# A change to a kernel

A Trainium2 kernel in raw Bass. Each change is traced through the code before it is run; then its result is given, and at the end why.

## The inputs

From the reference program:

~~~python
kernel_name = 'mk_seq_postln_d2_jaxref_r8_2be78f'
~~~

The reference program's inputs, by name, type and shape:

~~~text
L0_attn_x: float32 [1, 1024, 512]
L0_attn_A_log: float32 [512, 16]
L0_attn_D: float32 [512]
L0_attn_x_proj_w: float32 [48, 512]
L0_attn_dt_proj_w: float32 [512, 16]
L0_attn_dt_proj_b: float32 [512]
L0_ffn_W_gate: float16 [1792, 512]
L0_ffn_W_up: float16 [1792, 512]
L0_ffn_W_down: float16 [512, 1792]
L1_attn_wq: float32 [512, 512]
L1_attn_wk: float32 [512, 512]
L1_attn_wv: float32 [512, 512]
L1_attn_wo: float32 [512, 512]
L1_ffn_gate_qweight: int32 [64, 1376]
L1_ffn_gate_scales: float16 [4, 1376]
L1_ffn_gate_zeros: int32 [4, 172]
L1_ffn_up_qweight: int32 [64, 1376]
L1_ffn_up_scales: float16 [4, 1376]
L1_ffn_up_zeros: int32 [4, 172]
L1_ffn_down_qweight: int32 [172, 512]
L1_ffn_down_scales: float16 [11, 512]
L1_ffn_down_zeros: int32 [11, 64]
~~~

## The kernel

This version passes the check below. Parts that the changes do not touch are left out, as marked.

~~~python
import concourse.bass as bass
from concourse import mybir
from contextlib import ExitStack
P = 128
T = 1024
TT = T // P
D = 512
DC = D // P
NS = 16
DTR = 16
F0 = 1792
M0 = F0 // P
F1 = 1376
M1 = (F1 + P - 1) // P
TAIL = F1 - (M1 - 1) * P
NH = 32
HD = D // NH
NP = NH // 2
GH = 4
NG = NH // GH
HALF = 512
EPS = 1e-5
WS = 256.0
# ... lines 24 to 29 stand in the diff
    def __init__(self, eng, sem):
        self.eng, self.sem, self.at = eng, sem, 0
    def done(self, ins):
        ins.then_inc(self.sem, 1)
        self.at = self.at + 1
        self.eng.wait_ge(self.sem, self.at)
    def loop(self, i, per):
        self.base = self.at
        self.at = self.base + i * per
    def end(self, passes, per):
        self.at = self.base + passes * per
def build(nc, x_fm, a_log, d_skip, xw, dtw, wg0, wu0, wd0, wq, wk, wv, wo,
          w1_q, w1_s, w1_z, ident, fold, mask, cos, sin, shifts, out):
    f32, f16, bf16, i32, u8 = mybir.dt.float32, mybir.dt.float16, mybir.dt.bfloat16, mybir.dt.int32, mybir.dt.uint8
# ... lines 44 to 46 left out
    ds = bass.ds
    ctx = ExitStack()
    with ctx:
        arena = ctx.enter_context(nc.sbuf_tensor("arena", [P, 200 * 256], f32))
        def view(kb, cols, dt):
            size = 4 if dt in (f32, i32) else 2
            a = int(kb * 256)
            return arena[:, a:a + cols * size // 4].bitcast(dt) if dt != f32 else arena[:, a:a + cols]
        def small(name, shape, dt=f32):
            return ctx.enter_context(nc.sbuf_tensor(name, shape, dt))
        def sem(name):
            return ctx.enter_context(nc.semaphore(name))
        ps = ctx.enter_context(nc.psum_tensor("ps", [P, 8, HALF], f32))
# ... lines 60 to 72 stand in the diff
        dt_in = view(146, T, f32)
        e_, log_e, small_e = view(150, T, f32), view(194, T, f32), view(198, T, f16)
        wg0_sb = view(158, DC * F0, f16).rearrange("p (c m) -> p c m", c=DC)
        wu0_sb = view(172, DC * F0, f16).rearrange("p (c m) -> p c m", c=DC)
        wd0_sb = view(186, M0 * D, f16).rearrange("p (m d) -> p m d", m=M0)
        xtok = view(16, TT * D, f32).rearrange("p (i d) -> p i d", i=TT)
        xh = view(32, DC * T, f16).rearrange("p (c t) -> p c t", c=DC)
        xl = view(40, DC * T, f16).rearrange("p (c t) -> p c t", c=DC)
        hh = view(48, M0 * T, f16).rearrange("p (m t) -> p m t", m=M0)
        hl = view(76, M0 * T, f16).rearrange("p (m t) -> p m t", m=M0)
        sg = view(104, 2 * T, f32).rearrange("p (b t) -> p b t", b=2)
        h32 = view(112, 2 * T, f32).rearrange("p (b t) -> p b t", b=2)
        wraw = view(0, 2 * DC * D, f32).rearrange("p (b c d) -> p b c d", b=2, c=DC)
        wsp = view(120, 4 * 2 * DC * D, f16).rearrange("p (w s c d) -> p w s c d", w=4, s=2, c=DC)
        ident_sb = small("ident_sb", [P, P])
        fold_sb = small("fold_sb", [P, 2 * NS])
        alog_sb = small("alog_sb", [P, DC, NS])
        negA = small("negA", [P, DC, NS])
        dskip_sb = small("dskip_sb", [P, DC])
        series_sb = small("series_sb", [P, 1])
        square_sb = small("square_sb", [P, 1])
        xw_sb = small("xw_sb", [P, DC, 2 * NS + DTR])
        dtw_sb = small("dtw_sb", [2 * NS + DTR + 1, D])
# ... lines 96 to 101 left out
        tok_stack = view(0, 2 * NH * 64, f16).rearrange("p (w h d) -> p w h d", w=2, h=NH)
        rot_a = view(188, 2 * D, f32).rearrange("p (w h d) -> p w h d", w=2, h=NH)
        rot_b = view(192, 2 * D, f32).rearrange("p (w h d) -> p w h d", w=2, h=NH)
        q_st = view(48, NP * T, f16).rearrange("p (r t) -> p r t", r=NP)
        k_st = view(80, NP * T, f16).rearrange("p (r t) -> p r t", r=NP)
# ... lines 107 to 109 left out
        v_ring = [view(kb, TT * GH * 32, f32).rearrange("p (i a d) -> p i a d", i=TT, a=GH) for kb in (172, 176)]
        k_pad = [view(kb, GH * T, f16).rearrange("p (a t) -> p a t", a=GH) for kb in (112, 120)]
# ... lines 112 to 129 left out
        ld_tab, tables_made = sem("ld_tab"), sem("tables_made")
        q_proj, k_proj, v_proj = sem("q_proj"), sem("k_proj"), sem("v_proj")
        roped, rope_summed, stack_high, stack_low, stacks_set = (
            sem("roped"), sem("rope_summed"), sem("stack_high"), sem("stack_low"), sem("stacks_set"))
        q_turned, k_turned, q_kept, k_kept, v_kept = (
            sem("q_turned"), sem("k_turned"), sem("q_kept"), sem("k_kept"), sem("v_kept"))
        pads_zeroed, v_ones = sem("pads_zeroed"), sem("v_ones")
        k_first = [sem(f"k_first{i}") for i in range(TT)]
        k_padded = [[sem(f"k_padded{slot}_{half}") for half in range(2)] for slot in range(2)]
        v_ringed, ring_full, ring_read = sem("v_ringed"), sem("ring_full"), sem("ring_read")
        m_joined, m_negated, m_rows, r_made = sem("m_joined"), sem("m_negated"), sem("m_rows"), sem("r_made")
        st_full, exp_done, pv_step, o_kept = sem("st_full"), sem("exp_done"), sem("pv_step"), sem("o_kept")
        o_turned, oh_done, ol_done = sem("o_turned"), sem("oh_done"), sem("ol_done")
# ... lines 143 to 186 left out
        def group_order(side):
# ... lines 188 to 200 left out
            while main or side:
# ... lines 202 to 211 left out
                if s <= m + SIDE_FIRST:
                    step = side.pop(0)
                    cols = sum(x[2] for x in SEARCH[step[2]][2]) if step[0] == "search" else 0
                    pe_at = s + (cols * col if cols else 0.45)
                    dve.append(max(dve[-1], pe_at) + (0.4 if step[0] == "out" else 0.0) + 0.07 + (cols or HALF) * 1.04e-3)
                else:
                    step, cost, after = main.pop(0)
                    pe_at = m + cost
                    if after:
                        act.append(max(act[-1], pe_at) + after)
                        exps_of[step[1]] = act[-1]
                        if step[1] == TT // 2 - 1:
                            padded = pe_at + 3.0
                        if step[:2] == ("keys", 0) and step[2][-1] == GH - 1:
                            act[-1] += 0.9
                            kept = act[-1] + 0.2
                order.append(step)
            return order
        NB = 2 * DC + DC
        w_words = [view(kb, NB * P, i32) for kb in (156, 162)]
        w_scales = [view(kb, NB * P, f16) for kb in (168, 171)]
        w_zeros = [view(kb, NB * P // PACK, i32) for kb in (174, 175)]
        w_nib = view(182, NB * P, i32)
        w_full = view(80, NB * P, f32)
        z_nib = view(196, NB * P // 2, f16).bitcast(u8)
        o_half = view(198, D, f16)
        gu = [view(kb, 2 * 2 * DC * P, f16).rearrange("p (s b n) -> p s b n", s=2, b=2 * DC) for kb in (56, 60)]
        wd1 = view(124, 2 * M1 * D, f16).rearrange("p (s m d) -> p s m d", s=2, m=M1)
        h1h = view(102, M1 * T, f16).rearrange("p (m t) -> p m t", m=M1)
        h1l = view(32, M1 * T, f16).rearrange("p (m t) -> p m t", m=M1)
        sg1 = view(0, 2 * T, f32).rearrange("p (b t) -> p b t", b=2)
        h132 = view(8, 2 * T, f32).rearrange("p (b t) -> p b t", b=2)
        shift_sb = small("shift_sb", [P, 1], i32)
        ld_shift = sem("ld_shift")
        ld_w1 = [sem("ld_w1_0"), sem("ld_w1_1")]
        w1_nib, w1_full, w1_scaled, w1_high, w1_low = (
            sem("w1_nib"), sem("w1_full"), sem("w1_scaled"), sem("w1_high"), sem("w1_low"))
        gate1_done, up1_done, silu1_done, h1_done, h1h_done, h1l_done = (
            sem("gate1_done"), sem("up1_done"), sem("silu1_done"), sem("h1_done"), sem("h1h_done"), sem("h1l_done"))
        out_stored = [sem("out_stored0"), sem("out_stored1")]
        ld_xw, ld_small, ld_w0 = sem("ld_xw"), sem("ld_small"), sem("ld_w0")
        ld_x = [sem(f"ld_x{c}") for c in range(DC)]
        ld_wraw = [sem(f"ld_wraw{w}") for w in range(4)]
# ... lines 255 to 261 stand in the diff
        ln_in, ln_taken, var_done, sdev_done, x_normed = sem("ln_in"), sem("ln_taken"), sem("var_done"), sem("sdev_done"), sem("x_normed")
        x_turned, xh_done, xl_done = sem("x_turned"), sem("xh_done"), sem("xl_done")
        gate_done, up_done, silu_done, h_done, hh_done, hl_done = (
            sem("gate_done"), sem("up_done"), sem("silu_done"), sem("h_done"), sem("hh_done"), sem("hl_done"))
        w_high, w_low = sem("w_high"), sem("w_low")
        dve_own, act_own = sem("dve_own"), sem("act_own")
        block = ctx.enter_context(nc.Block())
        @block.sync
        def _(sp):
            sp.dma_start(xw_sb[:], xw.rearrange("(c p) r -> p c r", p=P)).then_inc(ld_xw, 16)
            for c in range(DC):
                sp.dma_start(xT[:, c, :], x_fm[c * P:(c + 1) * P, :]).then_inc(ld_x[c], 16)
            for dst, src in ((fold_sb[:], fold), (dtw_sb[2 * NS:, :], dtw), (dskip_sb[:], d_skip),
# ... lines 275 to 280 stand in the diff
            sp.wait_ge(ln_in, TT)
            for w, src in enumerate((wq, wk, wv, wo)):
                if w >= 2:
                    sp.wait_ge(w_low, w - 1)
                sp.dma_start(wraw[:, w % 2], src.rearrange("(c p) d -> p c d", p=P)).then_inc(ld_wraw[w], 16)
            for dst, src in ((cos_sb[:], cos.rearrange("(i p) d -> p i d", p=P)),
                             (sin_sb[:], sin.rearrange("(i p) d -> p i d", p=P)), (mask_sb[:], mask)):
                sp.dma_start(dst, src).then_inc(ld_tab, 16)
            def pad_keys(g, slot, half):
                at = slice(half * HALF, (half + 1) * HALF)
                for b in range(2):
                    sp.dma_start(k_pad[slot][64 * b:64 * b + 64, b::2, at],
                                 k_st[64 * b:64 * b + 64, ds(2 * g, 2), at]).then_inc(k_padded[slot][half], 16)
            def put_rows(g, use):
                sp.wait_ge(ring_read, use)
                for b in range(2):
                    for r in range(2):
                        sp.dma_start(q_st[64 * b + 48:64 * b + 49, ds(2 * g + r, 1), :],
                                     m_row[2 * r + b:2 * r + b + 1, :].unsqueeze(1)).then_inc(m_rows, 16)
            sp.wait_ge(pads_zeroed, 1)
            for i in range(TT):
                sp.wait_ge(k_kept, i + 1)
                at = slice(i * P, (i + 1) * P)
                for b in range(2):
                    sp.dma_start(k_pad[0][64 * b:64 * b + 64, b::2, at],
                                 k_st[64 * b:64 * b + 64, 0:2, at]).then_inc(k_first[i], 16)
            sp.wait_ge(pads_zeroed, 2)
            for half in range(2):
                pad_keys(1, 1, half)
            sp.wait_ge(q_kept, TT)
            put_rows(0, turned_at(side_steps(False, 0, True)))
            def sync_body(g, slot, first=False, ahead=True):
                if ahead:
                    sp.wait_ge(st_full, EXPS * g + TT // 2 * GH)
                    pad_keys(g + 2, slot, 0)
                put_rows(g + 1, ring_base(g) + turned_at(side_steps(not first, LEAD, ahead)))
                if ahead:
                    sp.wait_ge(st_full, EXPS * (g + 1))
                    pad_keys(g + 2, slot, 1)
            sync_body(0, 0, first=True)
            with sp.Fori(0, 2) as k:
# ... lines 322 to 325 left out
            sp.dma_start(shift_sb[:], shifts).then_inc(ld_shift, 16)
            def load_tile(m, slot):
                sp.dma_start(w_words[slot][:], w1_q[ds(m, 1)].rearrange("m r n -> (m r) n")).then_inc(ld_w1[slot], 16)
                sp.dma_start(w_scales[slot][:], w1_s[ds(m, 1), :].broadcast_to([P, NB * P])).then_inc(ld_w1[slot], 16)
                sp.dma_start(w_zeros[slot][:], w1_z[ds(m, 1), :].broadcast_to([P, NB * P // PACK])).then_inc(ld_w1[slot], 16)
            sp.wait_ge(v_ringed, NG)
            sp.wait_ge(pv_step, (NG - 1) * TT)
            load_tile(0, 0)
            load_tile(1, 1)
            with sp.Fori(1, M1 // 2) as k:
                for u in range(2):
                    sp.wait_ge(w1_nib, 2 * k + u - 1)
                    sp.wait_ge(w1_scaled, 2 * k + u - 1)
                    load_tile(2 * k + u, u)
            sp.wait_ge(w1_nib, M1 - 2)
            sp.wait_ge(w1_scaled, M1 - 2)
            load_tile(M1 - 1, 0)
            for t in range(TT):
                sp.wait_ge(x_normed, 3 * TT + t + 1)
                sp.dma_start(out[0, t * P:(t + 1) * P, :], xn[:, t % 2, :]).then_inc(out_stored[t % 2], 16)
            for u in range(2):
                sp.wait_ge(out_stored[u], 16 * TT // 2)
        @block.tensor
        def _(pe):
            pe.wait_ge(ld_xw, 16)
            for c in range(DC):
                pe.wait_ge(ld_x[c], 16)
                for h in range(2):
                    last = nc.tensor.matmul(banks(6 + h, 1)[0:2 * NS + DTR, :], xw_sb[:, c, :],
                                            xT[:, c, h * HALF:(h + 1) * HALF], start=(c == 0), stop=(c == DC - 1))
            last.then_inc(xp_done, 1)
            def dt_linear(c):
                for h in range(2):
# ... lines 359 to 411 stand in the diff
            def norm_stage(ln, make, turn=True, straight=False, between=None):
                def produce(t, u, first):
                    if not first:
                        pe.wait_ge(ln_taken if ln else x_normed, TT * max(ln - 1, 0) + t + 1 - len(LN_BANKS[ln]))
                    make(t, LN_BANKS[ln][t % 4] if ln == 0 else u).then_inc(ln_in, 1)
                def turn_tile(t, u, first):
                    pe.wait_ge(x_normed, TT * ln + t + 1)
                    if not first:
                        pe.wait_ge(xl_done, TT * ln + t - 1)
                    for c in range(DC):
                        last = nc.tensor.transpose(ps[:, 2 + u, c * P:(c + 1) * P], xn[:, u, c * P:(c + 1) * P], ident_sb[:])
                    last.then_inc(x_turned, 1)
# ... lines 424 to 429 left out
                if not straight:
                    with pe.Fori(2, TT // 2) as k:
# ... lines 432 to 440 left out
            def turn_residual(t, u):
                for c in range(DC):
                    last = nc.tensor.transpose(ps[:, u, c * P:(c + 1) * P], xT[:, c, t * P:(t + 1) * P], ident_sb[:])
                return last
            pe.wait_ge(y_taken, DC)
            def project(w, src_h, src_l, t, bank, signal):
                for c in range(DC):
                    for part, s in ((src_h, 0), (src_l, 0), (src_h, 1)):
                        last = nc.tensor.matmul(banks(bank, 1), part[:, c, ds(t * P, P)], wsp[:, w, s, c, :],
                                                start=(c == 0 and part is src_h and s == 0), stop=(c == DC - 1 and s == 1))
                return last.then_inc(signal, 1) if signal is not None else last
# ... lines 452 to 456 left out
            def gate_up0(m, u, halves=(0, 1), first=False):
                for w, bank, free, signal in ((wg0_sb, 4 - 4 * u, silu_done, gate_done), (wu0_sb, 6 - 4 * u, h_done, up_done)):
                    if not first:
                        pe.wait_ge(free, m - 1)
                    elif halves == (0,):
                        pe.wait_ge(x_normed, bank + 1)
                    for c in range(DC):
                        for part in (xh, xl):
                            for h in halves:
                                last = nc.tensor.matmul(banks(bank + h, 1), w[:, c, ds(m * P, P)],
                                                        part[:, c, h * HALF:(h + 1) * HALF],
                                                        start=(c == 0 and part is xh), stop=(c == DC - 1 and part is xl))
                    if halves != (0,):
                        last.then_inc(signal, 1)
# ... lines 471 to 481 left out
            def down0(t, u):
                for m in range(M0):
                    if isinstance(t, int) and t == 0 and m == M0 - 1:
                        pe.wait_ge(hl_done, M0)
                    for part in (hh, hl):
                        last = nc.tensor.matmul(banks(u, 1), part[:, m, ds(t * P, P)], wd0_sb[:, m, :],
# ... lines 488 to 495 left out
            def turn_stack(w, t):
                pe.wait_ge(stack_low, 2 * t + w + 1)
                for r in range(NP):
                    last = nc.tensor.transpose(turned[:, r * P:(r + 1) * P],
# ... lines 500 to 506 left out
            def search(g, slot, k, use, n):
                i, _, slices = SEARCH[k]
                bank = ring_slot(use, n)
                for a, key, w, col in slices:
                    dst = ps[:, bank, col:col + w]
                    diag = key + w == P * (i + 1)
                    last = nc.tensor.matmul(dst, q_st[:, ds(2 * g + a // 2, 1), i * P:(i + 1) * P].rearrange("p a t -> p (a t)"),
                                            k_pad[slot][:, a, key:key + w], start=True, stop=not diag)
                    if diag:
                        last = nc.tensor.matmul(dst[:, w - P:w], ident_b[:], mask_b[:], start=False, stop=True)
# ... lines 517 to 538 left out
            def turn_maxima(g, use, n):
                pe.wait_ge(m_negated, g + 1)
                bank = ring_slot(use, n)
                dst = ps[:, bank, :].bitcast(f16)
                for i in range(TT):
                    last = nc.tensor.transpose(dst[0:GH, i * P:(i + 1) * P], m_neg[:, i, :], ident_h[:])
                last.then_inc(ring_full, 1)
            def keys(g, slot, j, heads, e):
                w = T - P * j
                bank = 2 + 2 * (e % 2)
                if not (isinstance(g, int) and g == 0 and e < 2):
                    pe.wait_ge(exp_done, EXPS * g + e - 1)
                for b, a in enumerate(heads):
                    row = ds(2 * g + a // 2, 1)
                    for h in range(2 if w > HALF else 1):
                        lo, hi = h * HALF, min(w, (h + 1) * HALF)
                        dst = ps[:, bank + b + h, 0:hi - lo]
                        last = nc.tensor.matmul(dst, k_pad[slot][:, a, j * P:(j + 1) * P],
                                                q_st[:, row, j * P + lo:j * P + hi].rearrange("p a t -> p (a t)"),
                                                start=True, stop=(h == 1))
                        if h == 0:
                            last = nc.tensor.matmul(dst[:, 0:P], mask_b[:], ident_b[:], start=False, stop=True)
                last.then_inc(st_full, 1)
            def values(slot, j, k):
                pieces = value_pieces(j)
                bank, lo, hi, col = pieces[k]
                for a in range(GH):
                    last = nc.tensor.matmul(ps[32 * a:32 * a + 32, bank, lo:hi], v_ring[slot][:, j, a, :],
# ... lines 567 to 569 left out
            def turn_out(use, n, half):
                bank = ring_slot(use, n)
                for b in range(4):
                    i = 4 * half + b
                    last = nc.tensor.transpose(ps[:, bank, b * P:(b + 1) * P], o_raw[:, i * P:(i + 1) * P], ident_sb[:])
# ... lines 575 to 610 left out
            for kind, *at in side_steps(False, EARLY, True):
                if kind == "search" and at[0] == 0:
                    pe.wait_ge(k_first[SEARCH[at[1]][0]], 32)
# ... lines 614 to 632 left out
            for t in range(TT):
                if t >= 4:
                    pe.wait_ge(ol_done, t - 3)
                for c in range(DC):
                    last = nc.tensor.transpose(ps[:, 4 + t % 4, c * P:(c + 1) * P], o_tok[:, t, c * P:(c + 1) * P], ident_sb[:])
                last.then_inc(o_turned, 1)
# ... lines 639 to 641 left out
            def gate_up1(m, u, halves=(0, 1), first=False):
                for w, bank, free, signal in ((0, 4 - 4 * u, silu1_done, gate1_done), (1, 6 - 4 * u, h1_done, up1_done)):
                    if not first:
                        pe.wait_ge(free, m - 1)
                    for c in range(DC):
                        for s, part in ((0, x3h), (0, x3l), (1, x3h)):
                            for h in halves:
                                last = nc.tensor.matmul(banks(bank + h, 1), gu[u][:, s, w * DC + c, :],
                                                        part[:, c, h * HALF:(h + 1) * HALF],
                                                        start=(c == 0 and s == 0 and part is x3h), stop=(c == DC - 1 and s == 1))
                    if halves != (0,):
                        last.then_inc(signal, 1)
# ... lines 654 to 663 left out
            with pe.Fori(1, M1 // 2) as k:
# ... lines 665 to 667 left out
            def down1(t, u):
                for m in range(M1):
                    if isinstance(t, int) and t == 0 and m == M1 - 1:
                        pe.wait_ge(h1l_done, M1)
                    for part, s in ((h1h, 0), (h1l, 0), (h1h, 1)):
                        last = nc.tensor.matmul(banks(u, 1), part[:, m, ds(t * P, P)], wd1[:, s, m, :],
                                                start=(m == 0 and part is h1h and s == 0), stop=(m == M1 - 1 and s == 1))
                return last
            pe.wait_ge(silu1_done, M1)
            pe.wait_ge(h1l_done, M1 - 1)
            norm_stage(3, down1, turn=False)
        @block.scalar
        def _(act):
            own = Tally(act, act_own)
            nc.scalar.preload_act_table_set("natural_log_exp_and_others")
            act.wait_ge(ld_small, 5 * 16)
            own.done(nc.scalar.activation(negA[:], alog_sb[:], ACT.Exp))
            nc.scalar.mul(negA[:], negA[:], -1.0).then_inc(negA_done, 1)
            act.wait_ge(negA_done, 1)
# ... lines 687 to 692 stand in the diff
                    if c:
                        act.wait_ge(dt_done, c)
                    nc.scalar.activation(e_[:], banks(DT_BANK[c], 2), ACT.Abs).then_inc(z_abs, 1)
# ... lines 696 to 724 stand in the diff
                    nc.scalar.copy(XH[ln][:, :, ds(t * P, P)], ps[:, 2 + u, :].rearrange("p (c t) -> p c t", c=DC)).then_inc(xh_done, 1)
                def root(t, u):
                    act.wait_ge(var_done, TT * ln + t + 1)
                    nc.scalar.activation(sdev[:, u:u + 1], vare[:, u:u + 1], ACT.Sqrt).then_inc(sdev_done, 1)
                root(0, 0)
                root(1, 1)
                with act.Fori(0, TT // 2 - 1) as k:
                    for u in range(2):
                        if turn:
                            high(2 * k + u, u)
                        root(2 * k + u + 2, u)
                if turn:
# ... lines 737 to 743 left out
            def ffn0(m, u, first):
# ... lines 745 to 747 left out
                nc.scalar.activation(sg[:, u, :], banks(4 - 4 * u, 2), ACT.Silu).then_inc(silu_done, 1)
                act.wait_ge(h_done, m + 1)
                nc.scalar.copy(hh[:, m, :], h32[:, u, :]).then_inc(hh_done, 1)
# ... lines 751 to 753 left out
            with act.Fori(2, M0 // 2) as k:
# ... lines 755 to 758 left out
            nc.scalar.copy(mask_b[:], mask_sb[:]).then_inc(tables_made, 1)
            nc.scalar.copy(ident_b[:], ident_sb[:]).then_inc(tables_made, 1)
            nc.scalar.copy(ident_h[:], ident_sb[:]).then_inc(tables_made, 1)
            nc.scalar.preload_act_table_set("natural_log_exp_and_others")
            def keep_queries(t):
                act.wait_ge(q_turned, t + 1)
                nc.scalar.copy(q_st[:, :, ds(t * P, P)], banks(6, 2).bitcast(f16).rearrange("p (r t) -> p r t", r=NP)).then_inc(q_kept, 1)
            def stack(t, first):
                for w in range(2):
# ... lines 768 to 771 left out
                    nc.scalar.copy(dst[:, :, 0:3:2, :] if w == 0 else dst,
                                   rot_a[:, w].unsqueeze(2).broadcast_to([P, NH, 2, HD])).then_inc(stack_high, 1)
                act.wait_ge(v_proj, t + 1)
                nc.scalar.mul(v_tok[:, t, :], banks(qkv_bank(t, 2), 1), 1.0 / WS).then_inc(v_kept, 1)
# ... lines 776 to 781 left out
            def keep_out(g, use):
                act.wait_ge(pv_step, TT * (g + 1))
                act.wait_ge(ring_read, use)
                nc.scalar.copy(o_raw[:], banks(6, 2)).then_inc(o_kept, 1)
            def body(g, first=False):
                e = 0
                for j in range(TT):
# ... lines 789 to 791 left out
                    for heads in exp_units(j):
                        act.wait_ge(st_full, EXPS * g + e + 1)
                        bank, a = 2 + 2 * (e % 2), heads[0]
# ... lines 795 to 798 left out
                        nc.scalar.activation(dst, src, ACT.Exp, scale=float(HD) ** -0.5).then_inc(exp_done, 1)
# ... lines 800 to 839 left out
        def _(pool):
            for c in range(DC):
                def step(n, u, first):
                    i = n + NS * c
                    pool.wait_ge(scan_done, i + 1)
                    if c == 0:
                        pool.wait_ge(c_kept, n + 1)
                    if not first:
                        pool.wait_ge(y_added, i - 3)
                    nc.gpsimd.tensor_tensor(hC[u][:], hst[:, u % 2, :], c_all[:, n, :], ALU.mult).then_inc(hc_done, 1)
# ... lines 850 to 870 left out
            def stack(t):
                for w in range(2):
                    pool.wait_ge(roped, 2 * t + w + 1)
                    nc.gpsimd.tensor_tensor(rot_a[:, w], rot_a[:, w], rot_b[:, w], ALU.add).then_inc(rope_summed, 1)
                for w in range(2):
                    pool.wait_ge(stack_high, 2 * t + w + 1)
                    at = 16 if w == 0 else 32
                    nc.gpsimd.tensor_tensor(tok_stack[:, w, :, at:at + HD], rot_a[:, w], tok_stack[:, w, :, 0:HD],
                                            ALU.subtract).then_inc(stack_low, 1)
            with pool.Fori(0, TT) as t:
# ... lines 881 to 885 left out
            def ring_values(g, slot, first=False):
                if not first:
                    pool.wait_ge(pv_step, TT * (g - 1))
                nc.gpsimd.tensor_copy(v_ring[slot][:, :, :, 0:HD],
                                      v_tok[:, :, ds(g * GH * HD, GH * HD)].rearrange("p i (a d) -> p i a d", a=GH)).then_inc(v_ringed, 1)
            ring_values(0, 0, True)
            ring_values(1, 1, True)
            with pool.Fori(1, NG // 2) as k:
                for u in range(2):
                    ring_values(2 * k + u, u)
            for m in range(2):
                pool.wait_ge(w1_full, m + 1)
                nc.gpsimd.tensor_tensor(w_full[:], w_full[:], w_scales[m][:], ALU.mult).then_inc(w1_scaled, 1)
            keep(2)
            with pool.Fori(1, M1 // 2) as k:
                for u in range(2):
                    pool.wait_ge(w1_full, 2 * k + u + 1)
                    nc.gpsimd.tensor_tensor(w_full[:], w_full[:], w_scales[u][:], ALU.mult).then_inc(w1_scaled, 1)
            pool.wait_ge(w1_full, M1)
            nc.gpsimd.tensor_tensor(w_full[:], w_full[:], w_scales[0][:], ALU.mult).then_inc(w1_scaled, 1)
        @block.vector
# ... lines 907 to 913 stand in the diff
            nc.vector.memset(dt_in[2 * NS:4 * NS, :], 1.0).then_inc(consts_made, 1)
            own.done(nc.vector.memset(bc[:], 0.0))
            dve.wait_ge(xp_done, 1)
            R = 2 * NS
            own.done(nc.vector.tensor_copy(bc[0:R, :], banks(6, 2)[0:R, :]))
            own.done(nc.vector.tensor_tensor(rest[0:R, :], banks(6, 2)[0:R, :], bc[0:R, :], ALU.subtract))
# ... lines 920 to 927 stand in the diff
                elif part == 1:
# ... lines 929 to 971 stand in the diff
                    return banks(LN_BANKS[ln][t % len(LN_BANKS[ln])], 1)
                def take(t):
                    dve.wait_ge(ln_in, TT * ln + t + 1)
                    if scale is None:
                        return
                    dve.wait_ge(x_kept, TT * (ln - 1) + t + 1)
                    src = xtok[:, t, :]
                    if ln == 3:
                        nc.vector.tensor_scalar(o_half[:], bank(t), scale, None, ALU.mult).then_inc(ln_taken, 1)
                        dve.wait_ge(ln_taken, TT * (ln - 1) + t + 1)
                        own.done(nc.vector.tensor_tensor(src, src, o_half[:], ALU.add))
                    else:
                        nc.vector.scalar_tensor_tensor(src, bank(t), scale, src, ALU.mult, ALU.add).then_inc(ln_taken, 1)
                        dve.wait_ge(ln_taken, TT * (ln - 1) + t + 1)
                def stats(t):
                    return nc.vector.bn_stats(st6[:], bank(t) if scale is None else xtok[:, t, :])
                def variance(t, u):
                    own.done(nc.vector.bn_aggr(mv[:, u, :], st6[:]))
                    nc.vector.tensor_scalar(vare[:, u:u + 1], mv[:, u, 1:2], EPS, None, ALU.add).then_inc(var_done, 1)
                def root_taken(t, u):
                    dve.wait_ge(sdev_done, TT * ln + t + 1)
                    own.done(nc.vector.reciprocal(rstd[:], sdev[:, u:u + 1]))
                def normalise(t, u):
                    if ln == 3 and t >= 2:
                        dve.wait_ge(out_stored[u], 16 * (t // 2))
                    elif ln or t >= 2:
# ... lines 998 to 1000 left out
                    src = bank(t) if scale is None else xtok[:, t, :]
                    nc.vector.tensor_scalar(xn[:, u, :], src, mv[:, u, 0:1], rstd[:], ALU.subtract, ALU.mult).then_inc(x_normed, 1)
                def low(t, u):
                    dve.wait_ge(xh_done, TT * ln + t + 1)
                    nc.vector.tensor_tensor(XL[ln][:, :, ds(t * P, P)], ps[:, 2 + u, :].rearrange("p (c t) -> p c t", c=DC),
                                            XH[ln][:, :, ds(t * P, P)], ALU.subtract).then_inc(xl_done, 1)
                take(0)
                own.done(stats(0))
# ... lines 1009 to 1026 left out
            def weight_low(w):
                dve.wait_ge(w_high, w + 1)
                nc.vector.scalar_tensor_tensor(wsp[:, w, 1], wraw[:, w % 2], WS, wsp[:, w, 0], ALU.mult, ALU.subtract).then_inc(w_low, 1)
            def ffn0(m, u, first):
# ... lines 1031 to 1034 left out
                nc.vector.tensor_tensor(h32[:, u, :], sg[:, u, :], banks(6 - 4 * u, 2), ALU.mult).then_inc(h_done, 1)
                dve.wait_ge(hh_done, m + 1)
                nc.vector.tensor_tensor(hl[:, m, :], h32[:, u, :], hh[:, m, :], ALU.subtract).then_inc(hl_done, 1)
# ... lines 1038 to 1175 left out
def kernel(**inputs):
# ... lines 1177 to 1188 left out
    def tiles(kind, rows):
        per = P if kind != "zeros" else P // PACK
        at = np.zeros((M1, rows, 3 * DC, per), get["L1_ffn_gate_" + kind].dtype)
        for i, name in enumerate(("gate", "up")):
            a = get[f"L1_ffn_{name}_{kind}"].reshape(DC, rows, -1)
            for m in range(M1):
                part = a[:, :, m * per:(m + 1) * per]
                at[m, :, i * DC:(i + 1) * DC, :part.shape[2]] = part.transpose(1, 0, 2)
        a = get["L1_ffn_down_" + kind]
        for m in range(M1):
            part = a[m * rows:(m + 1) * rows]
# ... lines 1200 to 1222 left out
~~~

## The check

Each version is built for the chip and then run in the instruction-level simulator with its race detector on. The run must end, and the outputs must be finite and agree with the reference within bounds. A version can fail by a data race, a semaphore race, a deadlock, NaN or inf, wrong values, a read of memory that it has not written, or a refusal by the build. The simulator fills memory that was never written with NaN and refuses most reads of bytes that still belong to an earlier tile. The race detector takes semaphore waits and drains, with what follows from them, as order. Queue order serves between TensorE's matmuls and transposes, except in the row-tile case below; on another engine it does not order a compute instruction's write after an earlier compute instruction's read, whatever the distance. It also counts as data races, when nothing orders them, two engines on one PSUM bank and 32-partition quadrant, reads included; two matmuls from different row tiles of one tiling mode into one bank and quadrant; and two Pool instructions in which different Q7 cores both read or both write the same 16 partitions, the cores being counted from each operand's start partition. A wait on an engine's compute instruction covers its earlier compute instructions. Most reads of SBUF or PSUM bytes last written under another tensor's name are refused, padding included.

## Change 1, to the kernel above

~~~diff
--- before.py
+++ after.py
@@ -24,6 +24,8 @@
 PACK = 8
 SERIES = 2.0 ** -7
 DT_BANK = (4, 6, 4, 4)
+TURN_BANK = (2, 4, 4, 4)
+SUB = P // 2
 LN_BANKS = ((4, 5, 6, 7), (0, 1), (0, 1), (0, 1))
 LAG = 4
 class Tally:
@@ -60,13 +62,19 @@
         def banks(a, n):
             return ps[:, a:a + n, :].rearrange("p b n -> p (b n)")
         xT = view(0, DC * T, f32).rearrange("p (c t) -> p c t", c=DC)
-        dt_ = view(16, DC * T, f32).rearrange("p (c t) -> p c t", c=DC)
-        dtx = view(32, DC * T, f32).rearrange("p (c t) -> p c t", c=DC)
+        dt_ = view(16, 2 * T, f32).rearrange("p (c t) -> p c t", c=2)
+        dtx = view(32, T, f32)
+        dtx_tok = [view(kb, 2 * T, f16).rearrange("p (s q d) -> p s q d", s=2, q=TT) for kb in (36, 40)]
+        diag = [view(kb, 2 * TT * SUB, f16).rearrange("p (s q t) -> p s q t", s=2, q=TT)
+                for kb in (24, 26, 28, 30, 44, 46, 140, 142, 154, 172, 174, 176, 178, 180, 182, 184)]
+        b_tok = view(156, 2 * TT * NS, f16).rearrange("p (s q n) -> p s q n", s=2, q=TT)
+        ident64 = view(157, SUB, f16)
+        b_rows = view(128, T, f32)
         c_all = view(48, NS * T, f32).rearrange("p (n t) -> p n t", n=NS)
         dA = view(112, 2 * T, f32).rearrange("p (b t) -> p b t", b=2)
         hst = view(120, 2 * T, f32).rearrange("p (b t) -> p b t", b=2)
         hC = [view(kb, T, f32) for kb in (128, 132, 186, 190)]
-        sel = view(136, 2 * NS * P, bf16).rearrange("p (n m) -> p n m", n=2 * NS)
+        sel = view(136, NS * P, bf16).rearrange("p (n m) -> p n m", n=NS)
         bc = view(144, T, bf16)
         rest = view(108, T, f32)
         mid = view(104, T, bf16)
@@ -255,7 +263,11 @@
         sel_built, consts_made = sem("sel_built"), sem("consts_made")
         xp_done, bc_split, dtin_done, negA_done = sem("xp_done"), sem("bc_split"), sem("dtin_done"), sem("negA_done")
         dtl_done, z_abs, softlog, dt_done = sem("dtl_done"), sem("z_abs"), sem("softlog"), sem("dt_done")
-        b_bcast, c_bcast, c_kept = sem("b_bcast"), sem("c_bcast"), sem("c_kept")
+        c_bcast, c_kept = sem("c_bcast"), sem("c_kept")
+        b_kept, b_turned, b_high, diag_built, ident64_made = (
+            sem("b_kept"), sem("b_turned"), sem("b_high"), sem("diag_built"), sem("ident64_made"))
+        z_pos, dtx_done, dtx_turned, tok_high_done, tok_low_done = (
+            sem("z_pos"), sem("dtx_done"), sem("dtx_turned"), sem("tok_high_done"), sem("tok_low_done"))
         dA_done, dbx_done, scan_done, hc_done = sem("dA_done"), sem("dbx_done"), sem("scan_done"), sem("hc_done")
         y_added, y_taken = sem("y_added"), sem("y_taken")
         x_kept = sem("x_kept")
@@ -275,6 +287,7 @@
                              (alog_sb[:], a_log.rearrange("(c p) n -> p c n", p=P)), (ident_sb[:], ident)):
                 sp.dma_start(dst, src).then_inc(ld_small, 16)
             sp.dma_start(wg0_sb[:], wg0.rearrange("(c p) m -> p c m", p=P)).then_inc(ld_w0, 16)
+            sp.wait_ge(dbx_done, DC * NS)
             sp.dma_start(wu0_sb[:], wu0.rearrange("(c p) m -> p c m", p=P)).then_inc(ld_w0, 16)
             sp.wait_ge(y_added, DC * NS)
             sp.dma_start(wd0_sb[:], wd0.rearrange("(m p) d -> p m d", p=P)).then_inc(ld_w0, 16)
@@ -359,53 +372,74 @@
                     last = nc.tensor.matmul(banks(DT_BANK[c] + h, 1), dtw_sb[2 * NS:, c * P:(c + 1) * P],
                                             dt_in[2 * NS:2 * NS + DTR + 1, h * HALF:(h + 1) * HALF], start=True, stop=True)
                 last.then_inc(dtl_done, 1)
-            def bcast(row, bank, signal):
+            def bcast(n):
                 for h in range(2):
-                    last = nc.tensor.matmul(banks(bank + h, 1), sel[:, row, :], bc[:, h * HALF:(h + 1) * HALF],
+                    last = nc.tensor.matmul(banks(4 + h, 1), sel[:, n, :], bc[:, h * HALF:(h + 1) * HALF],
                                             start=True, stop=True)
-                last.then_inc(signal, 1)
+                last.then_inc(c_bcast, 1)
             def add_y(slot, start, stop):
                 for h in range(2):
                     last = nc.tensor.matmul(banks(6 + h, 1), ident_sb[:], hC[slot][:, h * HALF:(h + 1) * HALF],
                                             start=start, stop=stop)
                 last.then_inc(y_added, 1)
+            def turn_rows():
+                for q in range(TT):
+                    at = b_rows[0:NS, :].rearrange("p (r t) -> p r t", r=2)[:, :, q * SUB:(q + 1) * SUB]
+                    last = nc.tensor.transpose(ps[:, 0, q * NS:(q + 1) * NS], at, ident_sb[0:NS, 0:NS])
+                last.then_inc(b_turned, 1)
+            def turn_dtx(c):
+                pe.wait_ge(dtx_done, c + 1)
+                for q in range(TT):
+                    at = dtx[:].rearrange("p (r t) -> p r t", r=2)[:, :, q * SUB:(q + 1) * SUB]
+                    last = nc.tensor.transpose(ps[:, TURN_BANK[c] + q // 4, (q % 4) * P:(q % 4 + 1) * P], at, ident_sb[:])
+                last.then_inc(dtx_turned, 1)
+            def make_dbx(n, c):
+                i = n + NS * c
+                if i >= 2:
+                    pe.wait_ge(scan_done, i - 1)
+                if c == 0:
+                    pe.wait_ge(diag_built, n + 1)
+                if n == 0:
+                    pe.wait_ge(tok_low_done, c + 1)
+                for q in range(TT):
+                    for k, (s, e) in enumerate(((0, 0), (0, 1), (1, 0))):
+                        for r in range(2):
+                            rows = slice(SUB * r, SUB * r + SUB)
+                            last = nc.tensor.matmul(ps[:, 2 * (i % 2) + r, q * SUB:(q + 1) * SUB], dtx_tok[c % 2][rows, s, q, :],
+                                                    diag[n][rows, e, q, :], start=(k == 0), stop=(k == 2))
+                last.then_inc(dbx_done, 1)
             pe.wait_ge(dtin_done, 1)
             pe.wait_ge(ld_small, 5 * 16)
             dt_linear(0)
+            pe.wait_ge(b_kept, 1)
+            turn_rows()
             pe.wait_ge(bc_split, 1)
             dt_linear(1)
             pe.wait_ge(sel_built, 1)
+            pe.wait_ge(z_pos, 1)
+            bcast(0)
+            turn_dtx(0)
             for c in range(DC):
-                if c and c + 1 < DC:
-                    if c == 1:
-                        pe.wait_ge(c_kept, NS)
-                    else:
-                        pe.wait_ge(dt_done, c + 1)
-                    dt_linear(c + 1)
-                def step(n, u, lagged, start=False, stop=False, first=False):
+                for n in range(NS):
                     i = n + NS * c
-                    if not first:
-                        pe.wait_ge(scan_done, i - 1)
-                    bcast(n, 2 * (u % 2), b_bcast)
-                    if c == 0:
-                        if first and u == 0:
-                            pe.wait_ge(z_abs, 1)
-                            pe.wait_ge(dt_done, 1)
-                        else:
-                            pe.wait_ge(c_kept, n)
-                        bcast(n + NS, 4, c_bcast)
-                    if lagged:
+                    make_dbx(n, c)
+                    if c == 0 and n + 1 < NS:
+                        pe.wait_ge(c_kept, n + 1)
+                        bcast(n + 1)
+                    if 1 <= c < DC - 1 and n == 1:
+                        dt_linear(c + 1)
+                    if c + 1 < DC and n == (NS - 1 if c == 0 else 11):
+                        if c == 0:
+                            pe.wait_ge(c_kept, NS)
+                        turn_dtx(c + 1)
+                    if i >= LAG:
                         pe.wait_ge(hc_done, i - LAG + 1)
-                        if start and c:
-                            pe.wait_ge(y_taken, c)
-                        if start and c == 0:
-                            pe.wait_ge(dt_done, 2)
-                        add_y((u - LAG) % 4, start, stop)
-                for n in range(8):
-                    step(n, n % 4, c > 0 or n >= LAG, start=(n == LAG), stop=(n == LAG - 1), first=(c == 0 and n < 2))
-                with pe.Fori(2, NS // 4) as k:
-                    for u in range(4):
-                        step(4 * k + u, u, True)
+                        if n == LAG:
+                            if c:
+                                pe.wait_ge(y_taken, c)
+                            else:
+                                pe.wait_ge(z_pos, 2)
+                        add_y(i % 4, n == LAG, n == LAG - 1)
             for n in range(NS - LAG, NS):
                 pe.wait_ge(hc_done, (DC - 1) * NS + n + 1)
                 add_y(n % 4, False, n == NS - 1)
@@ -687,6 +721,7 @@
             act.wait_ge(xp_done, 1)
             act.wait_ge(consts_made, 4)
             nc.scalar.copy(dt_in[2 * NS:2 * NS + DTR, :], banks(6, 2)[2 * NS:2 * NS + DTR, :]).then_inc(dtin_done, 1)
+            nc.scalar.copy(b_rows[0:NS, :], banks(6, 2)[0:NS, :]).then_inc(b_kept, 1)
             def soft_log(c, part):
                 if part == 0:
                     act.wait_ge(dtl_done, c + 1)
@@ -696,29 +731,38 @@
                     act.wait_ge(z_abs, c + 1)
                     own.done(nc.scalar.activation(e_[:], e_[:], ACT.Exp, scale=-1.0))
                 elif part == 1:
-                    nc.scalar.activation(dt_[:, c, :], e_[:], ACT.Square, bias=square_sb[:], scale=3.0 ** -0.5).then_inc(softlog, 1)
+                    nc.scalar.activation(dt_[:, c % 2, :], e_[:], ACT.Square, bias=square_sb[:], scale=3.0 ** -0.5).then_inc(softlog, 1)
                     nc.scalar.activation(small_e[:], e_[:], ACT.Relu, bias=series_sb[:], scale=-1.0).then_inc(softlog, 1)
+                elif part == 2:
+                    nc.scalar.activation(log_e[:], e_[:], ACT.Ln, bias=1.0).then_inc(softlog, 1)
                 else:
-                    nc.scalar.activation(log_e[:], e_[:], ACT.Ln, bias=1.0).then_inc(softlog, 1)
-            for part in range(3):
+                    if c:
+                        act.wait_ge(dtx_turned, c)
+                    nc.scalar.activation(dtx[:], banks(DT_BANK[c], 2), ACT.Relu).then_inc(z_pos, 1)
+            def tok_high(c):
+                act.wait_ge(dtx_turned, c + 1)
+                nc.scalar.copy(dtx_tok[c % 2][:, 0].rearrange("p q d -> p (q d)"), banks(TURN_BANK[c], 2)).then_inc(tok_high_done, 1)
+            for part in range(4):
                 soft_log(0, part)
             for c in range(DC):
                 act.wait_ge(dt_done, c + 1)
-                def step(n, u, first):
+                def step(n):
                     i = n + NS * c
-                    if not (c == 0 and first):
+                    if i >= 2:
                         act.wait_ge(scan_done, i - 1)
-                    nc.scalar.activation(dA[:, u, :], dt_[:, c, :], ACT.Exp, scale=negA[:, c, ds(n, 1)]).then_inc(dA_done, 1)
+                    nc.scalar.activation(dA[:, i % 2, :], dt_[:, c % 2, :], ACT.Exp, scale=negA[:, c, n:n + 1]).then_inc(dA_done, 1)
                     if c == 0:
                         act.wait_ge(c_bcast, n + 1)
                         nc.scalar.copy(c_all[:, n, :], banks(4, 2)).then_inc(c_kept, 1)
-                for n in range(4):
-                    step(n, n % 2, n < 2)
-                    if n < 3 and c + 1 < DC:
-                        soft_log(c + 1, n)
-                with act.Fori(2, NS // 2) as k:
-                    for u in range(2):
-                        step(2 * k + u, u, False)
+                for n in range(NS):
+                    step(n)
+                    if c == 0 and n == 0:
+                        tok_high(0)
+                        soft_log(1, 3)
+                    if c + 1 < DC and 2 <= n < (5 if c == 0 else 6):
+                        soft_log(c + 1, (0, 1, 2)[n - 2] if c == 0 else (0, 3, 1, 2)[n - 2])
+                    if c + 1 < DC and n == (NS - 1 if c == 0 else 11):
+                        tok_high(c + 1)
             def norm_stage(ln, turn=True):
                 def high(t, u):
                     act.wait_ge(x_turned, TT * ln + t + 1)
@@ -907,7 +951,8 @@
         def _(dve):
             own = Tally(dve, dve_own)
             dve.wait_ge(ld_small, 5 * 16)
-            nc.vector.tensor_copy(sel[:], fold_sb[:].unsqueeze(2).broadcast_to([P, 2 * NS, P])).then_inc(sel_built, 1)
+            nc.vector.tensor_copy(sel[:], fold_sb[:, NS:].unsqueeze(2).broadcast_to([P, NS, P])).then_inc(sel_built, 1)
+            nc.vector.tensor_tensor(ident64[:], ident_sb[:, 0:SUB], ident_sb[:, SUB:P], ALU.add).then_inc(ident64_made, 1)
             nc.vector.tensor_scalar(dskip_sb[:], dskip_sb[:], 1.0, None, ALU.add).then_inc(consts_made, 1)
             nc.vector.memset(square_sb[:], -(3.0 ** 0.5) / 4).then_inc(consts_made, 1)
             nc.vector.memset(series_sb[:], SERIES).then_inc(consts_made, 1)
@@ -920,8 +965,20 @@
             own.done(nc.vector.tensor_copy(mid[0:R, :], rest[0:R, :]))
             own.done(nc.vector.tensor_copy(bc[R:2 * R, :], mid[0:R, :]))
             nc.vector.tensor_tensor(bc[2 * R:3 * R, :], rest[0:R, :], mid[0:R, :], ALU.subtract).then_inc(bc_split, 1)
+            dve.wait_ge(b_turned, 1)
+            b_src = ps[:, 0, 0:TT * NS].rearrange("p (q n) -> p q n", q=TT)
+            nc.vector.tensor_copy(b_tok[:, 0], b_src).then_inc(b_high, 1)
+            dve.wait_ge(b_high, 1)
+            nc.vector.tensor_tensor(b_tok[:, 1], b_src, b_tok[:, 0], ALU.subtract).then_inc(b_high, 1)
+            dve.wait_ge(b_high, 2)
+            dve.wait_ge(ident64_made, 1)
+            def build_diag(n):
+                mask64 = ident64[:].unsqueeze(1).broadcast_to([P, TT, SUB])
+                nc.vector.tensor_tensor(diag[n][:, 0], mask64, b_tok[:, 0, :, n:n + 1].broadcast_to([P, TT, SUB]), ALU.mult)
+                nc.vector.tensor_tensor(diag[n][:, 1], mask64, b_tok[:, 1, :, n:n + 1].broadcast_to([P, TT, SUB]),
+                                        ALU.mult).then_inc(diag_built, 1)
             def make_dt(c, part):
-                d = dt_[:, c, :]
+                d = dt_[:, c % 2, :]
                 if part == 0:
                     dve.wait_ge(softlog, 3 * c + 1)
                     own.done(nc.vector.scalar_tensor_tensor(d, d, 13.0 / 16, e_[:], ALU.add, ALU.mult))
@@ -929,43 +986,44 @@
                     dve.wait_ge(softlog, 3 * c + 3)
                     own.done(nc.vector.copy_predicated(log_e[:], small_e[:].bitcast(mybir.dt.uint16), d))
                 elif part == 2:
-                    dve.wait_ge(z_abs, c + 1)
-                    nc.vector.scalar_tensor_tensor(d, banks(DT_BANK[c], 2), 0.0, log_e[:], ALU.max, ALU.add).then_inc(dt_done, 1)
+                    dve.wait_ge(z_pos, c + 1)
+                    nc.vector.tensor_tensor(d, dtx[:], log_e[:], ALU.add).then_inc(dt_done, 1)
                 else:
                     dve.wait_ge(dt_done, c + 1)
-                    own.done(nc.vector.tensor_tensor(dtx[:, c, :], d, xT[:, c, :], ALU.mult))
-            def dbx(n, u, c):
-                i = n + NS * c
-                dve.wait_ge(b_bcast, i + 1)
-                nc.vector.tensor_tensor(banks(2 * (u % 2), 2), dtx[:, c, :], banks(2 * (u % 2), 2), ALU.mult).then_inc(dbx_done, 1)
-            def scan(n, u, c, first=False):
+                    nc.vector.tensor_tensor(dtx[:], d, xT[:, c, :], ALU.mult).then_inc(dtx_done, 1)
+            def tok_low(c):
+                dve.wait_ge(tok_high_done, c + 1)
+                nc.vector.tensor_tensor(dtx_tok[c % 2][:, 1].rearrange("p q d -> p (q d)"), banks(TURN_BANK[c], 2),
+                                        dtx_tok[c % 2][:, 0].rearrange("p q d -> p (q d)"), ALU.subtract).then_inc(tok_low_done, 1)
+            def scan(n, c):
                 i = n + NS * c
                 dve.wait_ge(dA_done, i + 1)
                 dve.wait_ge(dbx_done, i + 1)
-                if not first:
+                if i >= 2:
                     dve.wait_ge(hc_done, i - 1)
-                nc.vector.tensor_tensor_scan(hst[:, u % 2, :], dA[:, u % 2, :], banks(2 * (u % 2), 2), 0.0, ALU.mult, ALU.add).then_inc(scan_done, 1)
+                nc.vector.tensor_tensor_scan(hst[:, i % 2, :], dA[:, i % 2, :], banks(2 * (i % 2), 2), 0.0, ALU.mult, ALU.add).then_inc(scan_done, 1)
             def take_y(c):
                 dve.wait_ge(y_added, NS * (c + 1))
                 nc.vector.scalar_tensor_tensor(xT[:, c, :], xT[:, c, :], dskip_sb[:, c:c + 1], banks(6, 2),
                                                ALU.mult, ALU.add).then_inc(y_taken, 1)
+            build_diag(0)
+            build_diag(1)
             for part in range(4):
                 make_dt(0, part)
+            build_diag(2)
+            tok_low(0)
             dve.wait_ge(consts_made, 4)
             for c in range(DC):
-                for n in range(8):
-                    dbx(n, n % 4, c)
-                    scan(n, n % 4, c, c == 0 and n < 2)
+                for n in range(NS):
+                    if c + 1 < DC and n == (NS - 1 if c == 0 else 13):
+                        tok_low(c + 1)
+                    scan(n, c)
                     if c and n == 3:
                         take_y(c - 1)
-                    if c == 0 and 2 <= n < 6:
-                        make_dt(1, n - 2)
-                    elif n >= 4 and c and c + 1 < DC:
-                        make_dt(c + 1, n - 4)
-                with dve.Fori(2, NS // 4) as k:
-                    for u in range(4):
-                        dbx(4 * k + u, u, c)
-                        scan(4 * k + u, u, c)
+                    if c == 0 and n + 3 < NS:
+                        build_diag(n + 3)
+                    if c + 1 < DC and 6 <= n < 10:
+                        make_dt(c + 1, n - 6)
             take_y(DC - 1)
             def norm_stage(ln, scale, turn=True):
                 def bank(t):
~~~

### Trace

1. The diff, hunk by hunk.
 - Constants: TURN_BANK = (2,4,4,4) and SUB = 64.
 - Views: `dt_` shrinks to 2 slots at 16-24 KiB, `dtx` to one at 32-36. `dtx_tok` sits at 36 and 40, sixteen `diag` tiles of 2 KiB each are scattered, `b_tok` is at 156, `ident64` at 157, `b_rows` at 128, and `sel` is halved.
 - Semaphores: `b_bcast` goes. `b_kept`, `b_turned`, `b_high`, `diag_built`, `ident64_made`, `z_pos`, `dtx_done`, `dtx_turned`, `tok_high_done` and `tok_low_done` arrive.
 - sync: the `wu0` load waits for `dbx_done` 64.
 - tensor: `turn_rows` (bank 0), `turn_dtx` (TURN_BANK), `make_dbx` (banks 0-3), `bcast` (banks 4,5), and the loops unrolled.
 - scalar: the `b_rows` copy from banks 6,7, a Relu part of `soft_log`, `tok_high`, and an unrolled loop.
 - vector: `sel` for C only, `ident64`, `b_tok`, `build_diag`, `tok_low`, and `scan` without the `dbx` multiply.

2. Space and overlays. A `diag` view is 2*8*64*2 = 2048 B. The tiles at 24-30 end at 32, those at 44 and 46 end at 48 (`c_all`), 140 and 142 end at 144 (`bc`), and 154 ends at 156. Those at 172-184 end at 186, where `hC[2]` begins. `b_tok` is 512 B at 156 and `ident64` is 128 B at 157, both below `wg0_sb` at 158. The tiles at 172-186 lie under `wu0_sb`, whose load now follows `sp.wait_ge(dbx_done, DC * NS)`, the last PE read of any `diag`. That overlay is ordered.

3. `b_rows` at 128 shares bytes with `hC[0]`. Pool writes `hC[0]` after `scan_done` 1. That needs `dbx_done` 1, hence `diag_built` 1, hence `b_turned`, which follows PE's read of `b_rows`. Ordered.

4. Is the arithmetic right? `turn_dtx` views time as (r, 512) and takes 64 per r, so output row 64r+t' holds time 512r+64q+t'. `make_dbx` contracts rows 64r..64r+63 into bank 2*(i%2)+r, columns 64q onward, the same times. `diag` is `ident64` times B at that time, and `turn_rows` uses the same mapping. The kept products are high*high, high*low and low*high, so about fp32 precision survives. In each bank the three matmuls of a column group run consecutively with start on k == 0. A start clears bits, not data, so earlier groups keep their values. Values look right.

5. Do row tiles meet in a bank? Row tile 0 writes banks 0 and 2, row tile 64 writes banks 1 and 3. `turn_rows` wrote bank 0 earlier, and `diag_built` (through DVE's wait on `b_turned`) separates it. `turn_dtx(0)` wrote banks 2,3, and `tok_low_done` 1 is waited at n == 0, before i = 1. No collision.

6. Could `add_y` overwrite banks 6,7 while ACT still reads the dt result of c = 1? The Relu is covered by `pe.wait_ge(z_pos, 2)`, but the Abs comes after ACT's step 2. Before the first `add_y`, at n = 4, PE executes `pe.wait_ge(c_kept, n + 1)` = 5. ACT's fifth copy lies behind that Abs, so it is covered.

7. Does Square for c = 2 overwrite `dt_[:, 0]` while ACT's own dA reads of c = 0 are open? Square (part 1) comes at n = 4 of c = 1, after `act.wait_ge(scan_done, 19)`. Scan 18 required `dA_done` 19, which covers read 15. `dtx` is reused after `act.wait_ge(dtx_turned, c)`. Both are ordered.

8. Banks 4,5: `bcast(0)` waits for `z_pos` 1, after ACT's Abs and Relu. `tok_low` reads after `tok_high_done`, so ACT and DVE take turns in the turn banks. `turn_dtx(1)` follows `c_kept` 16. At c = 1, `dt_linear(2)` comes at n = 1, after `scan_done` 16 (i-1) at i = 17. DVE runs `tok_low(1)` before `scan(15, 0)`, the sixteenth scan, so this is covered.

9. Banks 6,7 at the start, with the new ACT read. PE writes partitions 0-47 of both and raises `xp_done`. ACT then runs `act.wait_ge(xp_done, 1)`, `act.wait_ge(consts_made, 4)`, the copy of partitions 32-47, and the new `nc.scalar.copy(b_rows[0:NS, :], banks(6, 2)[0:NS, :])`. The old copy used quadrant 1 only. The new one uses partitions 0-15, quadrant 0.

10. DVE after `dve.wait_ge(xp_done, 1)` runs `tensor_copy(bc[0:R, :], banks(6, 2)[0:R, :])` and then the subtract into `rest[0:R, :]`, which reads the same PSUM. R = 32, so these are partitions 0-31, quadrant 0 of banks 6 and 7. The Trainium skill's PSUM page says any two engines on one bank and quadrant collide, ScalarE read with VectorE read included.

11. Does any wait order the two? The fourth `consts_made` is the `dt_in` memset, which DVE issues before the `bc` memset and before both reads, so it does not cover them. ACT does not wait on `bc_split` or `dve_own` before its copy. DVE's first wait that follows from `b_kept` is `dve.wait_ge(b_turned, 1)`, after both reads. PE's `b_kept` and `bc_split` waits hold back only PE's later work. The pair is unordered in both directions.

12. Do they also overlap in time? ACT's first copy of 1024 columns and DVE's first copy both start near `xp_done`, each taking about a microsecond. DVE's subtract then runs beside ACT's `b_rows` copy, so actual overlap is likely.

13. Build legality. `turn_rows` and `turn_dtx` hand `transpose` a [.., 2, 64] pattern of f32. The partition is dim 0, and 128 columns fit the stationary operand. Whether the builder accepts a three-dim input is not shown. DVE's outputs to f16 go to SBUF, and the PSUM outputs are f32 from PE. No refusal follows from the printed lines.

14. Deadlock check: PE's `make_dbx(0)` needs `diag_built` 1 and `tok_low_done` 1. DVE reaches `tok_low(0)` after `make_dt` and `dtx_done`, PE has already issued `bcast(0)` and waits in `turn_dtx(0)`, and ACT does `tok_high(0)` after its first `c_kept`. The chain runs forward.

15. Weighing. Layout, reuse and the semaphore chain hold. The remaining fault is early and lies on every schedule: ACT's `b_rows` read and DVE's two reads share quadrant 0 of banks 6 and 7 with no wait between them. The forecast is a data race reported as a PSUM bank conflict. A builder objection to the three-dim transpose is the lesser risk.

Verdict before the run: it fails with a data race (chance of passing: 8 in 100).

### Result

The version was refused by the build.

~~~text
AssertionError: matmul: the stationary operand (lhsT) lowers to [[51200, 16], [512, 2], [1, 64]], which must be a [K, M] pattern with exactly one free dimension (got 3 dims including the partition dim); slice or rearrange lhsT so its free dims merge (the compiler back end: "RHS AP can only have one free dimension")
  line 1278, in kernel: build(nc, *args)
  line 361, in build: @block.tensor
  line 415, in _: turn_rows()
  line 388, in turn_rows: last = nc.tensor.transpose(ps[:, 0, q * NS:(q + 1) * NS], at, ident_sb[0:NS, 0:NS])
~~~

## Trying a fix

The message refuses the stationary operand of `turn_rows`. `[51200, 16]` is the partition dim; `[512, 2]` and `[1, 64]` are two free dims, since `at` takes 64 columns from each half, 512 apart. They cannot merge. The change's `turn_dtx` slices `dtx` the same way and would be refused next. A repair can supply 128 adjacent columns while output row 64r+t' still holds time 512r+64q+t', because `make_dbx` contracts by r. Storing both sources in order (q, r, t) does this; contiguous time slices would break that pairing. Separately, steps 9 to 11 hold: ACT's `b_rows` read and DVE's reads share quadrant 0 of banks 6 and 7 unordered. The copy also needs a wait on `bc_split`.

~~~diff
--- before.py
+++ after.py
@@ -385,5 +385,5 @@
             def turn_rows():
                 for q in range(TT):
-                    at = b_rows[0:NS, :].rearrange("p (r t) -> p r t", r=2)[:, :, q * SUB:(q + 1) * SUB]
+                    at = b_rows[0:NS, q * P:(q + 1) * P]
                     last = nc.tensor.transpose(ps[:, 0, q * NS:(q + 1) * NS], at, ident_sb[0:NS, 0:NS])
                 last.then_inc(b_turned, 1)
@@ -391,5 +391,5 @@
                 pe.wait_ge(dtx_done, c + 1)
                 for q in range(TT):
-                    at = dtx[:].rearrange("p (r t) -> p r t", r=2)[:, :, q * SUB:(q + 1) * SUB]
+                    at = dtx[:, q * P:(q + 1) * P]
                     last = nc.tensor.transpose(ps[:, TURN_BANK[c] + q // 4, (q % 4) * P:(q % 4 + 1) * P], at, ident_sb[:])
                 last.then_inc(dtx_turned, 1)
@@ -722,5 +722,7 @@
             act.wait_ge(consts_made, 4)
             nc.scalar.copy(dt_in[2 * NS:2 * NS + DTR, :], banks(6, 2)[2 * NS:2 * NS + DTR, :]).then_inc(dtin_done, 1)
-            nc.scalar.copy(b_rows[0:NS, :], banks(6, 2)[0:NS, :]).then_inc(b_kept, 1)
+            act.wait_ge(bc_split, 1)
+            nc.scalar.copy(b_rows[0:NS, :].rearrange("p (q r t) -> p r q t", q=TT, r=2),
+                           banks(6, 2)[0:NS, :].rearrange("p (r q t) -> p r q t", r=2, q=TT)).then_inc(b_kept, 1)
             def soft_log(c, part):
                 if part == 0:
@@ -991,5 +993,10 @@
                 else:
                     dve.wait_ge(dt_done, c + 1)
-                    nc.vector.tensor_tensor(dtx[:], d, xT[:, c, :], ALU.mult).then_inc(dtx_done, 1)
+                    for r in range(2):
+                        half = slice(r * HALF, (r + 1) * HALF)
+                        last = nc.vector.tensor_tensor(dtx[:].rearrange("p (q r t) -> p q r t", q=TT, r=2)[:, :, r, :],
+                                                       d[:, half].rearrange("p (q t) -> p q t", q=TT),
+                                                       xT[:, c, half].rearrange("p (q t) -> p q t", q=TT), ALU.mult)
+                    last.then_inc(dtx_done, 1)
             def tok_low(c):
                 dve.wait_ge(tok_high_done, c + 1)
~~~

Each transpose now reads one run of 128 columns, and column 64r+t' of slice q still means time 512r+64q+t', so `make_dbx` is unchanged. The two `dtx` products write disjoint halves, and `dtx_done` on the second covers the first. `bc_split` depends only on `ld_small`, `xp_done` and DVE's own work, so the added wait closes no cycle. The risks are the ACT copy's three free dims and a further race in the long change; both look moderate. Chance of passing: 75 in 100.

The patched version passed the check.

The run confirms that the patched version builds and passes the race detector; it was not run on a chip. The patch cures the refusal and keeps the change's part. The race wait was not tested alone, so no run shows its need; by the check's rule, ACT's copy and DVE's two reads do need an order. `bc_split` also orders more than needed: the PSUM reads end at the subtract into `rest`, so the overlap of ACT's copy with DVE's three later SBUF steps is given up.

## Why change 1 failed

The build's rule, taken from the message, is that a stationary operand (DoubleRow apart) is a [K, M] pattern with exactly one free dimension, and that `transpose` lowers its data to that operand. Before the change nothing was transposed here: `bcast` used whole rows of `sel`, and `turn_residual` turned contiguous runs of 128 columns.

The race of steps 9 to 11 falls under the check's rule on two engines in one PSUM bank and quadrant, reads included. Before the change ACT read only partitions 32-47 there, so DVE had quadrant 0 to itself.

On a chip. The build refuses this version, so no program exists and nothing reaches a chip.

The trace in hindsight. Step 13 went wrong. It saw the "[.., 2, 64] pattern", checked the partition dim and the 128 columns, and did say that acceptance of a three-dim input "is not shown". It still closed with "No refusal follows from the printed lines" and did not work out whether the free dims merge. The kernel's printed transposes of whole operands, such as `xn[:, u, c * P:(c + 1) * P]`, take one contiguous run. They gave no precedent for the split view and should have raised the weight of the open question.

Steps 9 to 11 hold by the code, but no run of the failing version tests them, since the build stopped first. The patched version adds `act.wait_ge(bc_split, 1)` before ACT's copy and passed with the race detector on; that increment follows both DVE reads. Step 15 ranked the race above a refusal that comes before any simulation.

To carry over. When a change gives a TensorE transpose or a stationary operand a split and sliced view, write out its steps and counts and check that the free dims merge into one. If they do not, the build refuses it (DoubleRow operands apart) before any race can be seen.
